# A change to a kernel

A Trainium2 kernel in raw Bass. Each change is traced through the code before it is run; then its result is given, and at the end why.

## The inputs

The reference program's inputs, by name, type and shape:

~~~text
L0_attn_x: float32 [16, 256, 128]
L0_attn_w_qkv: float32 [384, 128]
L0_attn_b_qkv: float32 [384]
L0_attn_w_proj: float32 [128, 128]
L0_attn_b_proj: float32 [128]
L0_attn_pos_independent: float32 [32, 2]
L0_ffn_Wqkv: float32 [6, 128, 3072]
L0_ffn_q_scale: float32 [6, 64]
L0_ffn_k_scale: float32 [6, 64]
L0_ffn_Wo: float32 [6, 1024, 128]
L0_ffn_ln_g: float32 [6, 128]
L0_ffn_ln_b: float32 [6, 128]
L0_ffn_W1: float32 [6, 128, 682]
L0_ffn_b1: float32 [6, 682]
L0_ffn_W2: float32 [6, 341, 128]
L0_ffn_b2: float32 [6, 128]
~~~

## The kernel

This version passes the check below. Parts that the changes do not touch are left out, as marked.

~~~python
from contextlib import ExitStack
import concourse.bass as bass
import numpy as np
from concourse import mybir
F32 = mybir.dt.float32
BF16 = mybir.dt.bfloat16
ALU = mybir.AluOpType
ACT = mybir.ActivationFunctionType
AX = mybir.AxisListType.X
P = 128
B, T, D = 16, 256, 128
TQ = T // P
H = 16
HD0 = D // H
STRIP = 32
HPC0 = P // STRIP
NC0 = H // HPC0
HD = 64
HPC = P // HD
NCH = H // HPC
L = 6
WIN = 32
FI = 341
FC = 3
WO_AT = {1: (0, 4), 2: (4, 5), 3: (5, 6), 4: (6, 8)}
KB = P + WIN
S0W = 3 * P
EPS = 1e-5
MASKED = -1e30
NORM_GUARD = 1e-24
SWAP = [(r + 16) % 32 for r in range(32)]
ORDER = [16 * a + r if r < 16 else HD // 2 + 16 * a + r - 16 for a in range(2) for r in range(32)]
C_ID, C_CAUSAL, C_LOCAL, C_COS, C_SIN, C_BLK, C_ONE, C_POS = 0, 128, 512, 832, 1344, 1856, 1984, 1985
C_N = C_POS + 2 * P
A_Q, A_K, A_V, A_P, A_N = 0, 512, 1024, 1152, 1280
V_BQ, V_BK, V_BV, V_BP, V_POS, V_N = 0, 4, 8, 9, 10, 11
WCH = 3 * P
WA_N = NCH * WCH + 4
F_O, F_1, F_2, F_V = 0, 1024, 1792, 2176
F_G, F_B, F_B1, F_B2 = F_V, F_V + 1, F_V + 2, F_V + 8
WF_N = F_V + 9
def sequence_kernel(nc, x, consts, toeplitz, hope_w, hope_v, attn_w, ffn_w, out):
    with ExitStack() as ctx:
        def sb(name, shape, dt=F32):
            return ctx.enter_context(nc.sbuf_tensor(name, shape, dt))
        def sem(name):
            return ctx.enter_context(nc.semaphore(name))
        stream = sb("stream", [P, B * T])
        skip = sb("skip", [P, B * T])
        cst = sb("cst", [P, C_N])
        toep = sb("toep", [P, 8 * S0W])
        hw = sb("hw", [P, A_N])
        hv = sb("hv", [P, V_N])
        wa = sb("wa", [P, WA_N])
        wf = sb("wf", [P, WF_N])
        identb = sb("identb", [P, P], BF16)
        causalb = sb("causalb", [P, S0W], BF16)
        localb = sb("localb", [P, 2 * KB], BF16)
        mean_w = sb("mean_w", [P, P])
        eps = sb("eps", [P, 1])
        hbias = sb("hbias", [P, 8])
        qh = sb("qh", [P, NC0, T])
        kh = sb("kh", [P, NC0, T])
        v0 = sb("v0", [P, TQ, H, HD0 + 1])
        nmax0 = sb("nmax0", [P, H, TQ])
        prob0 = sb("prob0", [P, 2, S0W])
        pt0 = sb("pt0", [P, 2, S0W])
        rec0 = sb("rec0", [P, TQ * H])
        ao0 = sb("ao0", [P, TQ, D])
        aot0 = sb("aot0", [P, T])
        dev = sb("dev", [P, T])
        dsq = sb("dsq", [P, T])
        logv = sb("logv", [P, T])
        rstd = sb("rstd", [P, T])
        xn = sb("xn", [P, T])
        xs = sb("xs", [P, T])
        cosw = sb("cosw", [P, 2 * T])
        sinw = sb("sinw", [P, 2 * T])
        sq = sb("sq", [P, 2 * T])
# ... lines 80 to 98 left out
        xm = sb("xm", [P, T])
        xs2 = sb("xs2", [P, T])
        fval = sb("fval", [P, FC, T])
        fgate = sb("fgate", [P, FC, T])
        fact = sb("fact", [P, FC, T])
        fh = sb("fh", [P, FC, T])
        total = sb("total", [P, 4, T * B // 4])
        def bank(name):
            return ctx.enter_context(nc.psum_tensor(name, [P, 512], F32))
        QK0, QK1, NV, S0, S1, TT, OO, FF = [bank(n) for n in ("QK0", "QK1", "NV", "S0", "S1", "TT", "OO", "FF")]
# ... lines 109 to 117 left out
        t0_done = sem("t0_done")
# ... lines 119 to 122 left out
        v_done = sem("v_done")
# ... lines 124 to 128 left out
        y_done = sem("y_done")
        fmean_done = sem("fmean_done")
        fvar_done = sem("fvar_done")
        w1_done = sem("w1_done")
        w2_done = sem("w2_done")
# ... lines 134 to 137 left out
        ln_ready = sem("ln_ready")
        k0_ready = sem("k0_ready")
        v0_ready = sem("v0_ready")
        max0_ready = sem("max0_ready")
        pt0_ready = sem("pt0_ready")
        rec0_ready = sem("rec0_ready")
        ao0_ready = sem("ao0_ready")
        x1_ready = sem("x1_ready")
        tables_ready = sem("tables_ready")
        xs_ready = sem("xs_ready")
        v_ready = sem("v_ready")
        qkc_ready = sem("qkc_ready")
        qkx_ready = sem("qkx_ready")
# ... lines 151 to 156 left out
        xm_ready = sem("xm_ready")
# ... lines 158 to 160 left out
        fxn_ready = sem("fxn_ready")
        fval_ready = sem("fval_ready")
        fh_ready = sem("fh_ready")
        xnew_ready = sem("xnew_ready")
# ... lines 165 to 180 left out
        fgate_ready = sem("fgate_ready")
        fact_ready = sem("fact_ready")
        qks_ready = sem("qks_ready")
        qkr_ready = sem("qkr_ready")
        kr_ready = sem("kr_ready")
        consts_in = sem("consts_in")
        hope_in = sem("hope_in")
        x_in = sem("x_in")
        wa_in = sem("wa_in")
        wf_in = sem("wf_in")
        out_in = sem("out_in")
        FIRST = 1
        block = ctx.enter_context(nc.Block())
        def slot(t, n):
            return t[:, bass.ds(n * T, T)]
        def present(p, lag, k0, k1):
            return k0 if p >= lag else k1
        def pipeline(eng, step, before_layer=None):
            with eng.Fori(0, L) as l:
                if before_layer:
                    before_layer(l)
                n0 = l * B
                for p in range(NCH):
                    step(n0, n0, 0, p, True, False, False)
                for p in range(NCH):
                    step(n0, n0 + 1, 1, p, True, True, False)
                with eng.Fori(2, B) as s:
                    for p in range(NCH):
                        step(n0, n0 + s, s, p, True, True, True)
                for p in range(NCH):
                    step(n0, n0 + B, B, p, False, True, True)
                step(n0, n0 + B + 1, B + 1, 0, False, False, True)
        @block.sync
        def _(sp):
            sp.dma_start(cst[:, :], consts).then_inc(consts_in, 16)
            sp.dma_start(hw[:, :], hope_w).then_inc(hope_in, 16)
            sp.dma_start(hv[:, :], hope_v).then_inc(hope_in, 16)
            sp.dma_start(toep[:, :], toeplitz).then_inc(hope_in, 16)
            for g in range(4):
                nb_ = B // 4
                sp.dma_start(stream[:, g * nb_ * T:(g + 1) * nb_ * T].rearrange("p (b t) -> p b t", t=T),
                             x[g * nb_:(g + 1) * nb_].rearrange("b p t -> p b t")).then_inc(x_in, 16)
            for l in range(L):
                sp.wait_ge(v_done, l * (B * NCH) + FIRST)
                sp.wait_ge(tables_ready, l + FIRST)
                sp.dma_start(wa[:, :], attn_w[l]).then_inc(wa_in, 16)
                sp.wait_ge(xnew_ready, l * B + FIRST)
                sp.dma_start(wf[:, :], ffn_w[l]).then_inc(wf_in, 16)
            for g in range(4):
                sp.wait_ge(total_ready, g + 1 + FIRST)
                sp.dma_start(out[g * 4:(g + 1) * 4].rearrange("b p t -> p b t"),
                             total[:, g, :].rearrange("p (b t) -> p b t", t=T)).then_inc(out_in, 16)
            sp.wait_ge(out_in, 64)
        @block.tensor
        def _(pe):
# ... lines 236 to 240 left out
            def norm_sums(src, k, b):
                pe.wait_ge(log_ready, b * 2 + k + FIRST)
                mm(FF[:, 0:T], mean_w[:, :], src, start=True, stop=True).then_inc(mean_done, 1)
                pe.wait_ge(dsq_ready, b * 2 + k + 1 + FIRST)
                mm(FF[:, 0:T], mean_w[:, :], dsq[:, :], start=True, stop=True).then_inc(var_done, 1)
# ... lines 246 to 255 left out
            with pe.Fori(0, B) as b:
# ... lines 257 to 320 left out
                mm(FF[:, 0:T], hw[:, A_P:A_P + P], aot0[:, :], start=True, stop=True).then_inc(y0_done, 1)
                pe.wait_ge(x1_ready, b + 1 + FIRST)
                norm_sums(slot(skip, b), 1, b)
            def step(n0, n, s, p, k0, k1, k2):
                G = n * NCH + p
                if p == 0 and k0 and not k1:
                    pe.wait_ge(wa_in, n0 + 16)
                if k0:
                    w, qk = p * WCH, (QK0, QK1)[p % 2]
                    if p == 0:
                        pe.wait_ge(xs_ready, n + 1 + FIRST)
                    pe.wait_ge(sq_ready, G - 1 + FIRST)
                    for i in range(2):
                        last = mm(qk[:, i * T:(i + 1) * T], wa[:, w + i * P:w + (i + 1) * P], xs[:, :],
                                  start=True, stop=True)
                    last.then_inc(qk_done, 1)
                    pe.wait_ge(guard_ready, G + FIRST)
                    for t in range(TQ):
                        last = mm(NV[:, t * P:(t + 1) * P], xs[:, t * P:(t + 1) * P],
                                  wa[:, w + 2 * P:w + 3 * P], start=True, stop=True)
                    last.then_inc(v_done, 1)
                if k2 and p == 0:
                    pe.wait_ge(fh_ready, n - 1 + FIRST)
                    for j in range(FC):
                        last = mm(FF[:, 0:T], wf[:, F_2 + j * P:F_2 + (j + 1) * P], fh[:, j, :],
                                  start=(j == 0), stop=(j == FC - 1))
                    last.then_inc(w2_done, 1)
                if k1:
                    if p == 1:
                        pe.wait_ge(wf_in, n0 + 16)
                        pe.wait_ge(xnew_ready, n - 1 + FIRST)
                    if p in WO_AT:
                        c0, c1 = WO_AT[p]
# ... lines 354 to 369 left out
                if k1 and p == 5:
                    pe.wait_ge(fdsq_ready, n + FIRST)
                    mm(FF[:, 0:T], mean_w[:, :], dsq[:, :], start=True, stop=True).then_inc(fvar_done, 1)
                if k1 and p == 6:
                    up(n, 1)
                if present(p, 2, k0, k1):
                    par = p % 2
                    pe.wait_ge(p_ready, G - 2 + FIRST)
# ... lines 378 to 399 left out
                        last = mm(o[:, i, :], pt[:, par, i * P:(i + 1) * P], vs[:, q4, 0, i, :],
                                  start=False, stop=(i == HPC - 1))
                    last.then_inc(pv_done, 1)
                if k0:
                    pe.wait_ge(sq_ready, G + 1 + FIRST)
                    pe.wait_ge(v_ready, G + 1 + FIRST)
                    mm(NV[:, 0:T], blk, sq[:, T:2 * T], start=True, stop=True)
                    for t in range(TQ):
# ... lines 408 to 420 left out
                    pe.wait_ge(xs2_ready, n + FIRST)
                    mm(FF[:, 0:T], mean_w[:, :], xs2[:, :], start=True, stop=True).then_inc(fmean_done, 1)
                if k1 and p == 5:
                    up(n, 0)
                if k1 and p == 6:
                    up(n, 2)
            def up(n, j):
                pe.wait_ge(fxn_ready, n + FIRST)
                if j:
                    pe.wait_ge(fval_ready, (n - 1) * FC + j + FIRST)
                for i in range(2):
                    w = F_1 + (2 * j + i) * P
                    last = mm(FF[:, i * T:(i + 1) * T], wf[:, w:w + P], xn[:, :], start=True, stop=True)
                last.then_inc(w1_done, 1)
            pipeline(pe, step)
        @block.vector
        def _(dve):
            v = nc.vector
            for own in (setup_ready, casts_ready, hbias_ready, dev_ready, ln_ready, k0_ready, v0_ready,
                        max0_ready, pt0_ready, rec0_ready, ao0_ready, x1_ready, tables_ready, xs_ready, v_ready,
                        qkc_ready, qkx_ready, guard_ready, max_ready, nb_ready, ptp_ready, rec_ready, ao_ready,
                        xm_ready, xs2_ready, fdev_ready, fnorm_ready, fxn_ready, fval_ready, fh_ready,
                        xnew_ready, total_ready):
# ... lines 444 to 446 left out
            v.memset(v0[:, :, :, :], 1.0)
            v.memset(vs[:, :, :, :, :], 1.0)
            v.memset(vp[:, :, :, :], 1.0)
            v.memset(xs[:, :], 0.0)
            v.memset(xs2[:, :], 0.0).then_inc(setup_ready, 1)
            dve.wait_ge(setup_ready, 1 + FIRST)
            dve.wait_ge(consts_in, 16)
# ... lines 454 to 463 left out
            def norm(src, dst, k, b):
                dve.wait_ge(mean_done, b * 2 + k + 1 + FIRST)
                dve.wait_ge(ln_ready, b * 2 + k + FIRST)
                v.tensor_tensor(dev[:, :], src, FF[:, 0:T], ALU.subtract).then_inc(dev_ready, 1)
                dve.wait_ge(rstd_ready, b * 2 + k + 1 + FIRST)
                v.tensor_tensor(dst, dev[:, :], rstd[:, :], ALU.mult).then_inc(ln_ready, 1)
# ... lines 470 to 506 left out
                v.scalar_tensor_tensor(slot(skip, b), FF[:, 0:T], hv[:, V_BP:V_BP + 1], slot(stream, b),
                                       ALU.add, ALU.add).then_inc(x1_ready, 1)
                norm(slot(skip, b), slot(stream, b), 1, b)
            def before_layer(l):
                dve.wait_ge(wa_in, l * 16 + 16)
                sc = NCH * WCH
                dve.wait_ge(qks_ready, l * (B * NCH) + FIRST)
                for i in range(2):
                    v.tensor_scalar(cosw[:, i * T:(i + 1) * T], cst[:, C_COS + i * T:C_COS + (i + 1) * T],
                                    wa[:, sc + 2 * i:sc + 2 * i + 1], None, ALU.mult)
                for i in range(2):
                    last = v.tensor_scalar(sinw[:, i * T:(i + 1) * T], cst[:, C_SIN + i * T:C_SIN + (i + 1) * T],
                                           wa[:, sc + 2 * i + 1:sc + 2 * i + 2], None, ALU.mult)
                last.then_inc(tables_ready, 1)
                dve.wait_ge(tables_ready, l + 1 + FIRST)
            def step(n0, n, s, p, k0, k1, k2):
                G = n * NCH + p
                if k0 and p == 0:
                    dve.wait_ge(v_done, G + FIRST)
                    dve.wait_ge(xnew_ready, n0 + FIRST)
                    src = slot(stream, s)
                    v.tensor_copy(xs[0:HD, :], src[0:HD, :])
                    v.tensor_copy(xs[HD:P, 1:T], src[HD:P, 0:T - 1]).then_inc(xs_ready, 1)
                if present(p, 1, k0, k1):
                    dve.wait_ge(n_done, G + FIRST)
                    dve.wait_ge(log2_ready, G - 1 + FIRST)
                    v.tensor_scalar(ng[:, :], NV[:, 0:T + 4], NORM_GUARD, None, ALU.max).then_inc(guard_ready, 1)
                if k1 and p == 5:
                    dve.wait_ge(fmean_done, n + FIRST)
                    v.tensor_tensor(dev[:, :], xs2[:, :], FF[:, 0:T], ALU.subtract).then_inc(fdev_ready, 1)
                if k1 and p == 6:
                    value(n, 0)
                if k1 and p == 7:
                    value(n, 2)
                if k0:
                    dve.wait_ge(qk_done, G + 1 + FIRST)
                    if p >= 2 or k1:
# ... lines 544 to 549 left out
                    if present(p, 5, k0, k1):
                        dve.wait_ge(pv_done, G - 4 + FIRST)
                    v.transpose(ptp[:, (p - 3) % 2, :, :], pb[0:WIN, (p - 3) % 2, :, 0:WIN]).then_inc(ptp_ready, 1)
                if k2 and p == 0:
                    dve.wait_ge(w2_done, n - 1 + FIRST)
                    v.scalar_tensor_tensor(slot(stream, s - 2), FF[:, 0:T], wf[:, F_B2:F_B2 + 1], xm[:, :],
                                           ALU.add, ALU.add).then_inc(xnew_ready, 1)
                if k0:
                    dve.wait_ge(v_done, G + 1 + FIRST)
                    nv = NV[:, 0:T].rearrange("p (t i e) -> p t i e", t=TQ, i=HPC)
                    v.tensor_copy(vs[:, p % 4, :, :, 0:HD], nv)
                    v.tensor_copy(vp[:, p % 4, :, 0:HD], nv[P - WIN:P, 0, :, :]).then_inc(v_ready, 1)
                if k1 and p == 4:
                    dve.wait_ge(y_done, n + FIRST)
                    dve.wait_ge(xnew_ready, n - 1 + FIRST)
                    v.tensor_tensor(xm[:, :], FF[:, 0:T], slot(stream, s - 1), ALU.add).then_inc(xm_ready, 1)
                    dve.wait_ge(xm_ready, n + FIRST)
                    v.tensor_copy(xs2[0:HD, :], xm[0:HD, :])
                    v.tensor_copy(xs2[HD:P, 1:T], xm[HD:P, 0:T - 1]).then_inc(xs2_ready, 1)
                if k1 and p == 5:
                    dve.wait_ge(frstd_ready, n + FIRST)
                    v.scalar_tensor_tensor(dev[:, :], dev[:, :], wf[:, F_G:F_G + 1], rstd[:, :], ALU.mult, ALU.mult)\
                        .then_inc(fnorm_ready, 1)
                    dve.wait_ge(fnorm_ready, n + FIRST)
                    v.tensor_scalar(xn[:, :], dev[:, :], wf[:, F_B:F_B + 1], None, ALU.add)\
                        .then_inc(fxn_ready, 1)
                if k1 and p == 6:
                    value(n, 1)
                if present(p, 2, k0, k1):
                    par = p % 2
                    dve.wait_ge(s_done, G - 1 + FIRST)
# ... lines 581 to 601 left out
                    v.tensor_tensor(ao[:, (p - 3) % 2, :, :].rearrange("p t (i e) -> p (t i) e", e=HD), o[:, :, 0:HD],
                                    rec[:, :].unsqueeze(2).to_broadcast([P, 4, HD]), ALU.mult)\
                        .then_inc(ao_ready, 1)
                if k1 and p == 7:
                    dve.wait_ge(fact_ready, n + FIRST)
                    dve.wait_ge(fval_ready, n * FC + FIRST)
                    v.tensor_tensor(fh[:, :, :], fval[:, :, :], fact[:, :, :], ALU.mult).then_inc(fh_ready, 1)
            def value(n, j):
                dve.wait_ge(fgate_ready, (n - 1) * FC + j + 1 + FIRST)
                v.tensor_scalar(fval[:, j, :], FF[:, 0:T], wf[:, F_B1 + 2 * j:F_B1 + 2 * j + 1], None, ALU.add)\
                    .then_inc(fval_ready, 1)
            dve.wait_ge(ln_ready, 2 * B + FIRST)
            pipeline(dve, step, before_layer)
            dve.wait_ge(xnew_ready, L * B + FIRST)
            for g in range(4):
                w = B * T // 4
                v.tensor_tensor(total[:, g, :], stream[:, g * w:(g + 1) * w], skip[:, g * w:(g + 1) * w], ALU.add)\
                    .then_inc(total_ready, 1)
        @block.scalar
        def _(act):
# ... lines 622 to 629 left out
            def norm(k, b):
                act.wait_ge(dev_ready, b * 2 + k + 1 + FIRST)
                a(dsq[:, :], dev[:, :], ACT.Square).then_inc(dsq_ready, 1)
                act.wait_ge(var_done, b * 2 + k + 1 + FIRST)
                a(logv[:, :], FF[:, 0:T], ACT.Ln, bias=eps[:, 0:1]).then_inc(log_ready, 1)
                act.wait_ge(log_ready, b * 2 + k + 1 + FIRST)
                a(rstd[:, :], logv[:, :], ACT.Exp, scale=-0.5).then_inc(rstd_ready, 1)
# ... lines 637 to 652 left out
                act.wait_ge(aot0_done, b + 1 + FIRST)
                a(aot0[:, :], NV[:, 0:T], ACT.Identity, bias=hv[:, V_BV:V_BV + 1]).then_inc(aot0_ready, 1)
                norm(1, b)
            def step(n0, n, s, p, k0, k1, k2):
                G = n * NCH + p
                if present(p, 1, k0, k1):
                    act.wait_ge(guard_ready, G + FIRST)
                    act.wait_ge(rn_ready, G - 1 + FIRST)
                    a(lg[:, :], ng[:, :], ACT.Ln).then_inc(log2_ready, 1)
                    act.wait_ge(log2_ready, G + FIRST)
                    if present(p, 3, k0, k1):
                        act.wait_ge(kr_ready, G - 2 + FIRST)
                        act.wait_ge(p_ready, G - 2 + FIRST)
                    a(rn[:, (p - 1) % 2, :], lg[:, :], ACT.Exp, scale=-0.5).then_inc(rn_ready, 1)
                if k1 and p == 5:
                    act.wait_ge(fdev_ready, n + FIRST)
                    a(dsq[:, :], dev[:, :], ACT.Square).then_inc(fdsq_ready, 1)
                if k1 and p == 6:
                    gate(n, 0)
                if k1 and p == 7:
                    gate(n, 2)
                if present(p, 3, k0, k1):
                    act.wait_ge(t_done, G - 2 + FIRST)
                    if present(p, 5, k0, k1):
                        act.wait_ge(pv_done, G - 4 + FIRST)
                    a(pt[:, (p - 3) % 2, :], TT[:, :], ACT.Copy).then_inc(pt_ready, 1)
                if k0:
                    act.wait_ge(qkx_ready, G + 1 + FIRST)
                    act.wait_ge(n_done, G + FIRST)
                    a(sq[:, :], (QK0, QK1)[p % 2][:, :], ACT.Square).then_inc(sq_ready, 1)
                if k1 and p == 5:
                    act.wait_ge(fvar_done, n + FIRST)
                    a(logv[:, :], FF[:, 0:T], ACT.Ln, bias=eps[:, 0:1]).then_inc(flog_ready, 1)
                    act.wait_ge(flog_ready, n + FIRST)
                    a(rstd[:, :], logv[:, :], ACT.Exp, scale=-0.5).then_inc(frstd_ready, 1)
                if k1 and p == 6:
                    gate(n, 1)
                if k1 and p == 7:
                    act.wait_ge(fgate_ready, n * FC + FIRST)
                    a(fact[:, :, :], fgate[:, :, :], ACT.Gelu).then_inc(fact_ready, 1)
                    nc.scalar.preload_act_table_set("natural_log_exp_and_others")
                if present(p, 2, k0, k1):
                    par = p % 2
                    act.wait_ge(nb_ready, G - 1 + FIRST)
                    if present(p, 4, k0, k1):
                        act.wait_ge(t_done, G - 3 + FIRST)
                        act.wait_ge(ptp_ready, G - 3 + FIRST)
                    for i, sc in enumerate((S0, S1)):
                        k, r = TQ * i, T + i
                        a(pa[:, par, i, :], sc[:, 0:P], ACT.Exp, bias=nb[:, par, k:k + 1],
                          scale=rn[:, par, r:r + 1])
                        k, r = k + 1, r + HPC
                        last = a(pb[:, par, i, :], sc[:, KB:2 * KB], ACT.Exp, bias=nb[:, par, k:k + 1],
                                 scale=rn[:, par, r:r + 1])
                    last.then_inc(p_ready, 1)
                if present(p, 4, k0, k1):
                    c = (p - 4) % NCH
                    act.wait_ge(aot_done, G - 3 + FIRST)
                    if c == 0 and k1:
                        act.wait_ge(y_done, n + FIRST)
                    a(aot[:, c, :], TT[:, 0:T], ACT.Copy).then_inc(aot_ready, 1)
            def gate(n, j):
                act.wait_ge(w1_done, (n - 1) * FC + j + 1 + FIRST)
                b1 = F_B1 + 2 * j + 1
                a(fgate[:, j, :], FF[:, T:2 * T], ACT.Identity, bias=wf[:, b1:b1 + 1]).then_inc(fgate_ready, 1)
            pipeline(act, step)
        @block.gpsimd
        def _(pool):
            g = nc.gpsimd
            for own in (qks_ready, qkr_ready, kr_ready):
                pool.sem_inc(own, FIRST)
            def step(n0, n, s, p, k0, k1, k2):
                G = n * NCH + p
                if present(p, 1, k0, k1):
                    par = (p - 1) % 2
                    pool.wait_ge(qkr_ready, G + FIRST)
                    pool.wait_ge(rn_ready, G + FIRST)
                    if present(p, 3, k0, k1):
                        pool.wait_ge(s_done, G - 2 + FIRST)
                    g.tensor_tensor(kr[:, par, :], qkr[:, par, T:2 * T], rn[:, par, 0:T], ALU.mult)\
                        .then_inc(kr_ready, 1)
                if k0:
                    par = p % 2
                    pool.wait_ge(qkx_ready, G + 1 + FIRST)
                    g.tensor_tensor(qks[:, par, :], qkx[:, par, :], sinw[:, :], ALU.mult).then_inc(qks_ready, 1)
                    pool.wait_ge(qks_ready, G + 1 + FIRST)
                    if p >= 2 or k1:
                        pool.wait_ge(s_done, G - 1 + FIRST)
                    g.tensor_tensor(qkr[:, par, :], qkc[:, par, :], qks[:, par, :], ALU.add).then_inc(qkr_ready, 1)
            pipeline(pool, step)
def constants():
    c = np.zeros((P, C_N), np.float32)
    c[:, C_ID:C_ID + P] = np.eye(P, dtype=np.float32)
# ... lines 746 to 764 left out
    for k, sc in enumerate((8.0 * scale, 1.0 / scale)):
        at = C_COS + k * T
        c[:, at:at + T] = np.tile((cos * sc).T[ORDER], (2, 1))
        at = C_SIN + k * T
        c[:, at:at + T] = np.tile((sin * sign * sc).T[ORDER], (2, 1))
# ... lines 770 to 788 left out
def kernel(**inputs):
# ... lines 790 to 799 left out
    for at, bt, k in ((A_Q, V_BQ, 0), (A_K, V_BK, 1)):
# ... lines 801 to 814 left out
    attn_w = np.zeros((L, P, WA_N), f)
    parts = np.stack([w[:, :, 0][..., order], w[:, :, 1][..., order], w[:, :, 2]], 3)
    attn_w[:, :, :NCH * WCH] = parts.reshape(L, D, NCH * WCH)
    for i, (nm, at) in enumerate((("q", order), ("q", partner), ("k", order), ("k", partner))):
        sc = g[f"L0_ffn_{nm}_scale"][:, at]
        attn_w[:, :HD, NCH * WCH + i] = sc
        attn_w[:, HD:, NCH * WCH + i] = sc
    ffn_w = np.zeros((L, P, WF_N), f)
# ... lines 823 to 841 left out
    for name, arr in (("x", x), ("consts", consts), ("toeplitz", toeplitz), ("hope_w", hope_w), ("hope_v", hope_v),
# ... lines 843 to 845 left out
        args.append(nc.dram_tensor(f"in_{name}", arr.shape, mybir.dt.from_np(arr.dtype), kind="ExternalInput").ap())
    args.append(nc.dram_tensor("out_y", (B, D, T), F32, kind="ExternalOutput").ap())
# ... lines 848 to 851 left out
~~~

## The check

Each version is built for the chip and then run in the instruction-level simulator with its race detector on. The run must end, and the outputs must be finite and agree with the reference within bounds. A version can fail by a data race, a semaphore race, a deadlock, NaN or inf, wrong values, a read of memory that it has not written, or a refusal by the build. The simulator fills memory that was never written with NaN and refuses most reads of bytes that still belong to an earlier tile.

## Change 1, to the kernel above

~~~diff
--- before.py
+++ after.py
@@ -4,6 +4,7 @@
 from concourse import mybir
 F32 = mybir.dt.float32
 BF16 = mybir.dt.bfloat16
+F32R = mybir.dt.float32r
 ALU = mybir.AluOpType
 ACT = mybir.ActivationFunctionType
 AX = mybir.AxisListType.X
@@ -22,7 +23,7 @@
 WIN = 32
 FI = 341
 FC = 3
-WO_AT = {1: (0, 4), 2: (4, 5), 3: (5, 6), 4: (6, 8)}
+WO_AT = {3: (0, 5), 4: (5, 8)}
 KB = P + WIN
 S0W = 3 * P
 EPS = 1e-5
@@ -36,9 +37,14 @@
 V_BQ, V_BK, V_BV, V_BP, V_POS, V_N = 0, 4, 8, 9, 10, 11
 WCH = 3 * P
 WA_N = NCH * WCH + 4
-F_O, F_1, F_2, F_V = 0, 1024, 1792, 2176
-F_G, F_B, F_B1, F_B2 = F_V, F_V + 1, F_V + 2, F_V + 8
-WF_N = F_V + 9
+F_O = 0
+F_1 = F_O + NCH * P
+F_G = F_1 + 2 * FC * P
+F_B = F_G + 1
+F_B1 = F_B + 1
+F_2 = F_B1 + 2 * FC
+F_B2 = F_2 + FC * P
+WF_N = F_B2 + 1
 def sequence_kernel(nc, x, consts, toeplitz, hope_w, hope_v, attn_w, ffn_w, out):
     with ExitStack() as ctx:
         def sb(name, shape, dt=F32):
@@ -48,8 +54,6 @@
         stream = sb("stream", [P, B * T])
         skip = sb("skip", [P, B * T])
         cst = sb("cst", [P, C_N])
-        toep = sb("toep", [P, 8 * S0W])
-        hw = sb("hw", [P, A_N])
         hv = sb("hv", [P, V_N])
         wa = sb("wa", [P, WA_N])
         wf = sb("wf", [P, WF_N])
@@ -58,22 +62,31 @@
         localb = sb("localb", [P, 2 * KB], BF16)
         mean_w = sb("mean_w", [P, P])
         eps = sb("eps", [P, 1])
-        hbias = sb("hbias", [P, 8])
-        qh = sb("qh", [P, NC0, T])
-        kh = sb("kh", [P, NC0, T])
-        v0 = sb("v0", [P, TQ, H, HD0 + 1])
-        nmax0 = sb("nmax0", [P, H, TQ])
-        prob0 = sb("prob0", [P, 2, S0W])
-        pt0 = sb("pt0", [P, 2, S0W])
-        rec0 = sb("rec0", [P, TQ * H])
-        ao0 = sb("ao0", [P, TQ, D])
-        aot0 = sb("aot0", [P, T])
         dev = sb("dev", [P, T])
         dsq = sb("dsq", [P, T])
         logv = sb("logv", [P, T])
         rstd = sb("rstd", [P, T])
         xn = sb("xn", [P, T])
-        xs = sb("xs", [P, T])
+        first = ExitStack()
+        def sb0(name, shape):
+            return first.enter_context(nc.sbuf_tensor(name, shape, F32))
+        toep = sb0("toep", [P, 8 * S0W])
+        hw = sb0("hw", [P, A_N])
+        hbias = sb0("hbias", [P, 8])
+        qh = sb0("qh", [P, NC0, T])
+        kh = sb0("kh", [P, NC0, T])
+        v0 = sb0("v0", [P, TQ, H, HD0 + 1])
+        nmax0 = sb0("nmax0", [P, H, TQ])
+        prob0 = sb0("prob0", [P, 2, S0W])
+        pt0 = sb0("pt0", [P, 2, S0W])
+        rec0 = sb0("rec0", [P, TQ * H])
+        ao0 = sb0("ao0", [P, TQ, D])
+        aot0 = sb0("aot0", [P, T])
+        first.close()
+        wh = sb("wh", [P, NCH * WCH], F32R)
+        wr = sb("wr", [P, NCH * WCH], F32R)
+        xh = sb("xh", [P, T], F32R)
+        xr = sb("xr", [P, T], F32R)
         cosw = sb("cosw", [P, 2 * T])
         sinw = sb("sinw", [P, 2 * T])
         sq = sb("sq", [P, 2 * T])
@@ -102,7 +115,6 @@
         fgate = sb("fgate", [P, FC, T])
         fact = sb("fact", [P, FC, T])
         fh = sb("fh", [P, FC, T])
-        total = sb("total", [P, 4, T * B // 4])
         def bank(name):
             return ctx.enter_context(nc.psum_tensor(name, [P, 512], F32))
         QK0, QK1, NV, S0, S1, TT, OO, FF = [bank(n) for n in ("QK0", "QK1", "NV", "S0", "S1", "TT", "OO", "FF")]
@@ -144,6 +156,9 @@
         ao0_ready = sem("ao0_ready")
         x1_ready = sem("x1_ready")
         tables_ready = sem("tables_ready")
+        split_ready = sem("split_ready")
+        high_ready = sem("high_ready")
+        xh_ready = sem("xh_ready")
         xs_ready = sem("xs_ready")
         v_ready = sem("v_ready")
         qkc_ready = sem("qkc_ready")
@@ -183,11 +198,14 @@
         qks_ready = sem("qks_ready")
         qkr_ready = sem("qkr_ready")
         kr_ready = sem("kr_ready")
+        sinw_ready = sem("sinw_ready")
         consts_in = sem("consts_in")
         hope_in = sem("hope_in")
         x_in = sem("x_in")
         wa_in = sem("wa_in")
-        wf_in = sem("wf_in")
+        wo_in = sem("wo_in")
+        w1_in = sem("w1_in")
+        w2_in = sem("w2_in")
         out_in = sem("out_in")
         FIRST = 1
         block = ctx.enter_context(nc.Block())
@@ -195,21 +213,33 @@
             return t[:, bass.ds(n * T, T)]
         def present(p, lag, k0, k1):
             return k0 if p >= lag else k1
-        def pipeline(eng, step, before_layer=None):
-            with eng.Fori(0, L) as l:
-                if before_layer:
-                    before_layer(l)
-                n0 = l * B
+        def pipeline(eng, step):
+            def sequence(l, s, k1, k2, role=None, more=True):
+                if role == "first":
+                    at = (0, B - 1, B - 2, 1)
+                elif role == "second":
+                    at = (1, 0, B - 1, 2)
+                elif role == "last":
+                    at = (B - 1, B - 2, B - 3, 0 if more else None)
+                else:
+                    at = (s, s - 1, s - 2, s + 1)
                 for p in range(NCH):
-                    step(n0, n0, 0, p, True, False, False)
-                for p in range(NCH):
-                    step(n0, n0 + 1, 1, p, True, True, False)
-                with eng.Fori(2, B) as s:
-                    for p in range(NCH):
-                        step(n0, n0 + s, s, p, True, True, True)
-                for p in range(NCH):
-                    step(n0, n0 + B, B, p, False, True, True)
-                step(n0, n0 + B + 1, B + 1, 0, False, False, True)
+                    step(l, l * B + s, at, p, True, k1, k2, role)
+            sequence(0, 0, False, False, "first")
+            sequence(0, 1, True, False, "second")
+            with eng.Fori(0, L - 1) as l:
+                with eng.Fori(2, B - 1) as s:
+                    sequence(l, s, True, True)
+                sequence(l, B - 1, True, True, "last")
+                sequence(l + 1, 0, True, True, "first")
+                sequence(l + 1, 1, True, True, "second")
+            with eng.Fori(2, B - 1) as s:
+                sequence(L - 1, s, True, True)
+            sequence(L - 1, B - 1, True, True, "last", more=False)
+            for p in range(NCH):
+                step(L - 1, L * B, (None, B - 1, B - 2, None), p, False, True, True, None)
+            for p in range(3):
+                step(L - 1, L * B + 1, (None, None, B - 1, None), p, False, False, True, None)
         @block.sync
         def _(sp):
             sp.dma_start(cst[:, :], consts).then_inc(consts_in, 16)
@@ -220,16 +250,29 @@
                 nb_ = B // 4
                 sp.dma_start(stream[:, g * nb_ * T:(g + 1) * nb_ * T].rearrange("p (b t) -> p b t", t=T),
                              x[g * nb_:(g + 1) * nb_].rearrange("b p t -> p b t")).then_inc(x_in, 16)
-            for l in range(L):
-                sp.wait_ge(v_done, l * (B * NCH) + FIRST)
+            sp.dma_start(wa[:, :], attn_w[0]).then_inc(wa_in, 16)
+            sp.dma_start(wf[:, F_O:F_1], ffn_w[0, :, F_O:F_1]).then_inc(wo_in, 16)
+            sp.dma_start(wf[:, F_1:F_2], ffn_w[0, :, F_1:F_2]).then_inc(w1_in, 16)
+            sp.dma_start(wf[:, F_2:WF_N], ffn_w[0, :, F_2:WF_N]).then_inc(w2_in, 16)
+            for l in range(1, L):
+                sp.wait_ge(split_ready, l * NCH + FIRST)
                 sp.wait_ge(tables_ready, l + FIRST)
+                sp.wait_ge(sinw_ready, l + FIRST)
                 sp.dma_start(wa[:, :], attn_w[l]).then_inc(wa_in, 16)
+                sp.wait_ge(y_done, l * B + FIRST)
+                sp.dma_start(wf[:, F_O:F_1], ffn_w[l, :, F_O:F_1]).then_inc(wo_in, 16)
+                sp.wait_ge(w1_done, l * B * FC + FIRST)
+                sp.wait_ge(fxn_ready, l * B + FIRST)
+                sp.wait_ge(fgate_ready, l * B * FC + FIRST)
+                sp.wait_ge(fval_ready, l * B * FC + FIRST)
+                sp.dma_start(wf[:, F_1:F_2], ffn_w[l, :, F_1:F_2]).then_inc(w1_in, 16)
+                sp.wait_ge(w2_done, l * B + FIRST)
                 sp.wait_ge(xnew_ready, l * B + FIRST)
-                sp.dma_start(wf[:, :], ffn_w[l]).then_inc(wf_in, 16)
+                sp.dma_start(wf[:, F_2:WF_N], ffn_w[l, :, F_2:WF_N]).then_inc(w2_in, 16)
             for g in range(4):
                 sp.wait_ge(total_ready, g + 1 + FIRST)
                 sp.dma_start(out[g * 4:(g + 1) * 4].rearrange("b p t -> p b t"),
-                             total[:, g, :].rearrange("p (b t) -> p b t", t=T)).then_inc(out_in, 16)
+                             skip[:, g * 4 * T:(g + 1) * 4 * T].rearrange("p (b t) -> p b t", t=T)).then_inc(out_in, 16)
             sp.wait_ge(out_in, 64)
         @block.tensor
         def _(pe):
@@ -321,33 +364,34 @@
                 mm(FF[:, 0:T], hw[:, A_P:A_P + P], aot0[:, :], start=True, stop=True).then_inc(y0_done, 1)
                 pe.wait_ge(x1_ready, b + 1 + FIRST)
                 norm_sums(slot(skip, b), 1, b)
-            def step(n0, n, s, p, k0, k1, k2):
+            def step(l, n, at, p, k0, k1, k2, role):
                 G = n * NCH + p
-                if p == 0 and k0 and not k1:
-                    pe.wait_ge(wa_in, n0 + 16)
                 if k0:
                     w, qk = p * WCH, (QK0, QK1)[p % 2]
+                    if role == "first":
+                        pe.wait_ge(split_ready, l * NCH + p + 1 + FIRST)
                     if p == 0:
                         pe.wait_ge(xs_ready, n + 1 + FIRST)
                     pe.wait_ge(sq_ready, G - 1 + FIRST)
                     for i in range(2):
-                        last = mm(qk[:, i * T:(i + 1) * T], wa[:, w + i * P:w + (i + 1) * P], xs[:, :],
-                                  start=True, stop=True)
+                        c = w + i * P
+                        o = qk[:, i * T:(i + 1) * T]
+                        mm(o, wr[:, c:c + P], xh[:, :], start=True, stop=False)
+                        mm(o, wh[:, c:c + P], xr[:, :], start=False, stop=False)
+                        last = mm(o, wh[:, c:c + P], xh[:, :], start=False, stop=True)
                     last.then_inc(qk_done, 1)
                     pe.wait_ge(guard_ready, G + FIRST)
                     for t in range(TQ):
-                        last = mm(NV[:, t * P:(t + 1) * P], xs[:, t * P:(t + 1) * P],
-                                  wa[:, w + 2 * P:w + 3 * P], start=True, stop=True)
+                        c = w + 2 * P
+                        o, ts = NV[:, t * P:(t + 1) * P], slice(t * P, (t + 1) * P)
+                        mm(o, xr[:, ts], wh[:, c:c + P], start=True, stop=False)
+                        mm(o, xh[:, ts], wr[:, c:c + P], start=False, stop=False)
+                        last = mm(o, xh[:, ts], wh[:, c:c + P], start=False, stop=True)
                     last.then_inc(v_done, 1)
-                if k2 and p == 0:
-                    pe.wait_ge(fh_ready, n - 1 + FIRST)
-                    for j in range(FC):
-                        last = mm(FF[:, 0:T], wf[:, F_2 + j * P:F_2 + (j + 1) * P], fh[:, j, :],
-                                  start=(j == 0), stop=(j == FC - 1))
-                    last.then_inc(w2_done, 1)
                 if k1:
-                    if p == 1:
-                        pe.wait_ge(wf_in, n0 + 16)
+                    if p == 3:
+                        if role == "second":
+                            pe.wait_ge(wo_in, l * 16 + 16)
                         pe.wait_ge(xnew_ready, n - 1 + FIRST)
                     if p in WO_AT:
                         c0, c1 = WO_AT[p]
@@ -370,8 +414,6 @@
                 if k1 and p == 5:
                     pe.wait_ge(fdsq_ready, n + FIRST)
                     mm(FF[:, 0:T], mean_w[:, :], dsq[:, :], start=True, stop=True).then_inc(fvar_done, 1)
-                if k1 and p == 6:
-                    up(n, 1)
                 if present(p, 2, k0, k1):
                     par = p % 2
                     pe.wait_ge(p_ready, G - 2 + FIRST)
@@ -400,6 +442,14 @@
                         last = mm(o[:, i, :], pt[:, par, i * P:(i + 1) * P], vs[:, q4, 0, i, :],
                                   start=False, stop=(i == HPC - 1))
                     last.then_inc(pv_done, 1)
+                if k1 and p in (6, 7):
+                    up(n, p - 5)
+                if k2 and p == 1:
+                    pe.wait_ge(fh_ready, n - 1 + FIRST)
+                    for j in range(FC):
+                        last = mm(FF[:, 0:T], wf[:, F_2 + j * P:F_2 + (j + 1) * P], fh[:, j, :],
+                                  start=(j == 0), stop=(j == FC - 1))
+                    last.then_inc(w2_done, 1)
                 if k0:
                     pe.wait_ge(sq_ready, G + 1 + FIRST)
                     pe.wait_ge(v_ready, G + 1 + FIRST)
@@ -421,9 +471,11 @@
                     pe.wait_ge(xs2_ready, n + FIRST)
                     mm(FF[:, 0:T], mean_w[:, :], xs2[:, :], start=True, stop=True).then_inc(fmean_done, 1)
                 if k1 and p == 5:
+                    if role == "second":
+                        pe.wait_ge(w1_in, l * 16 + 16)
                     up(n, 0)
-                if k1 and p == 6:
-                    up(n, 2)
+                if role == "second" and p == 7:
+                    pe.wait_ge(w2_in, l * 16 + 16)
             def up(n, j):
                 pe.wait_ge(fxn_ready, n + FIRST)
                 if j:
@@ -437,7 +489,8 @@
         def _(dve):
             v = nc.vector
             for own in (setup_ready, casts_ready, hbias_ready, dev_ready, ln_ready, k0_ready, v0_ready,
-                        max0_ready, pt0_ready, rec0_ready, ao0_ready, x1_ready, tables_ready, xs_ready, v_ready,
+                        max0_ready, pt0_ready, rec0_ready, ao0_ready, x1_ready, tables_ready, split_ready, high_ready,
+                        xh_ready, xs_ready, v_ready,
                         qkc_ready, qkx_ready, guard_ready, max_ready, nb_ready, ptp_ready, rec_ready, ao_ready,
                         xm_ready, xs2_ready, fdev_ready, fnorm_ready, fxn_ready, fval_ready, fh_ready,
                         xnew_ready, total_ready):
@@ -447,7 +500,6 @@
             v.memset(v0[:, :, :, :], 1.0)
             v.memset(vs[:, :, :, :, :], 1.0)
             v.memset(vp[:, :, :, :], 1.0)
-            v.memset(xs[:, :], 0.0)
             v.memset(xs2[:, :], 0.0).then_inc(setup_ready, 1)
             dve.wait_ge(setup_ready, 1 + FIRST)
             dve.wait_ge(consts_in, 16)
@@ -507,26 +559,28 @@
                 v.scalar_tensor_tensor(slot(skip, b), FF[:, 0:T], hv[:, V_BP:V_BP + 1], slot(stream, b),
                                        ALU.add, ALU.add).then_inc(x1_ready, 1)
                 norm(slot(skip, b), slot(stream, b), 1, b)
-            def before_layer(l):
-                dve.wait_ge(wa_in, l * 16 + 16)
-                sc = NCH * WCH
-                dve.wait_ge(qks_ready, l * (B * NCH) + FIRST)
-                for i in range(2):
-                    v.tensor_scalar(cosw[:, i * T:(i + 1) * T], cst[:, C_COS + i * T:C_COS + (i + 1) * T],
-                                    wa[:, sc + 2 * i:sc + 2 * i + 1], None, ALU.mult)
-                for i in range(2):
-                    last = v.tensor_scalar(sinw[:, i * T:(i + 1) * T], cst[:, C_SIN + i * T:C_SIN + (i + 1) * T],
-                                           wa[:, sc + 2 * i + 1:sc + 2 * i + 2], None, ALU.mult)
-                last.then_inc(tables_ready, 1)
-                dve.wait_ge(tables_ready, l + 1 + FIRST)
-            def step(n0, n, s, p, k0, k1, k2):
+            def split(k, c):
+                ws = slice(c * WCH, (c + 1) * WCH)
+                v.tensor_copy(wh[:, ws], wa[:, ws]).then_inc(high_ready, 1)
+                dve.wait_ge(high_ready, k + 1 + FIRST)
+                v.tensor_tensor(wr[:, ws], wa[:, ws], wh[:, ws], ALU.subtract).then_inc(split_ready, 1)
+            def shift(n, src):
+                v.tensor_copy(xh[0:HD, :], src[0:HD, :])
+                v.tensor_copy(xh[HD:P, 1:T], src[HD:P, 0:T - 1]).then_inc(xh_ready, 1)
+                dve.wait_ge(xh_ready, n + 2 + FIRST)
+                v.tensor_tensor(xr[0:HD, :], src[0:HD, :], xh[0:HD, :], ALU.subtract)
+                v.tensor_tensor(xr[HD:P, 1:T], src[HD:P, 0:T - 1], xh[HD:P, 1:T], ALU.subtract)\
+                    .then_inc(xs_ready, 1)
+            def step(l, n, at, p, k0, k1, k2, role):
                 G = n * NCH + p
-                if k0 and p == 0:
-                    dve.wait_ge(v_done, G + FIRST)
-                    dve.wait_ge(xnew_ready, n0 + FIRST)
-                    src = slot(stream, s)
-                    v.tensor_copy(xs[0:HD, :], src[0:HD, :])
-                    v.tensor_copy(xs[HD:P, 1:T], src[HD:P, 0:T - 1]).then_inc(xs_ready, 1)
+                if role == "first" and p == 0:
+                    dve.wait_ge(wa_in, l * 16 + 16)
+                    sc = NCH * WCH
+                    for i in range(2):
+                        last = v.tensor_scalar(cosw[:, i * T:(i + 1) * T], cst[:, C_COS + i * T:C_COS + (i + 1) * T],
+                                               wa[:, sc + 2 * i:sc + 2 * i + 1], None, ALU.mult)
+                    last.then_inc(tables_ready, 1)
+                    dve.wait_ge(tables_ready, l + 1 + FIRST)
                 if present(p, 1, k0, k1):
                     dve.wait_ge(n_done, G + FIRST)
                     dve.wait_ge(log2_ready, G - 1 + FIRST)
@@ -534,10 +588,19 @@
                 if k1 and p == 5:
                     dve.wait_ge(fmean_done, n + FIRST)
                     v.tensor_tensor(dev[:, :], xs2[:, :], FF[:, 0:T], ALU.subtract).then_inc(fdev_ready, 1)
-                if k1 and p == 6:
-                    value(n, 0)
-                if k1 and p == 7:
-                    value(n, 2)
+                if k1 and p in (6, 7):
+                    value(n - 1, p - 6)
+                if k2 and p == 0:
+                    value(n - 2, 2)
+                if k2 and p == 1:
+                    dve.wait_ge(fact_ready, n - 1 + FIRST)
+                    dve.wait_ge(fval_ready, (n - 1) * FC + FIRST)
+                    dve.wait_ge(w2_done, n - 2 + FIRST)
+                    v.tensor_tensor(fh[:, :, :], fval[:, :, :], fact[:, :, :], ALU.mult).then_inc(fh_ready, 1)
+                if k2 and p == 2:
+                    dve.wait_ge(w2_done, n - 1 + FIRST)
+                    v.scalar_tensor_tensor(slot(stream, at[2]), FF[:, 0:T], wf[:, F_B2:F_B2 + 1], xm[:, :],
+                                           ALU.add, ALU.add).then_inc(xnew_ready, 1)
                 if k0:
                     dve.wait_ge(qk_done, G + 1 + FIRST)
                     if p >= 2 or k1:
@@ -550,31 +613,33 @@
                     if present(p, 5, k0, k1):
                         dve.wait_ge(pv_done, G - 4 + FIRST)
                     v.transpose(ptp[:, (p - 3) % 2, :, :], pb[0:WIN, (p - 3) % 2, :, 0:WIN]).then_inc(ptp_ready, 1)
-                if k2 and p == 0:
-                    dve.wait_ge(w2_done, n - 1 + FIRST)
-                    v.scalar_tensor_tensor(slot(stream, s - 2), FF[:, 0:T], wf[:, F_B2:F_B2 + 1], xm[:, :],
-                                           ALU.add, ALU.add).then_inc(xnew_ready, 1)
                 if k0:
                     dve.wait_ge(v_done, G + 1 + FIRST)
                     nv = NV[:, 0:T].rearrange("p (t i e) -> p t i e", t=TQ, i=HPC)
                     v.tensor_copy(vs[:, p % 4, :, :, 0:HD], nv)
                     v.tensor_copy(vp[:, p % 4, :, 0:HD], nv[P - WIN:P, 0, :, :]).then_inc(v_ready, 1)
+                    if p == NCH - 1 and at[3] is not None:
+                        shift(n + 1, slot(stream, at[3]))
+                    if role == "last" and at[3] is not None:
+                        if p == 0:
+                            dve.wait_ge(wa_in, l * 16 + 32)
+                        split((l + 1) * NCH + p, p)
                 if k1 and p == 4:
                     dve.wait_ge(y_done, n + FIRST)
                     dve.wait_ge(xnew_ready, n - 1 + FIRST)
-                    v.tensor_tensor(xm[:, :], FF[:, 0:T], slot(stream, s - 1), ALU.add).then_inc(xm_ready, 1)
+                    v.tensor_tensor(xm[:, :], FF[:, 0:T], slot(stream, at[1]), ALU.add).then_inc(xm_ready, 1)
                     dve.wait_ge(xm_ready, n + FIRST)
                     v.tensor_copy(xs2[0:HD, :], xm[0:HD, :])
                     v.tensor_copy(xs2[HD:P, 1:T], xm[HD:P, 0:T - 1]).then_inc(xs2_ready, 1)
                 if k1 and p == 5:
+                    if role == "second":
+                        dve.wait_ge(w1_in, l * 16 + 16)
                     dve.wait_ge(frstd_ready, n + FIRST)
                     v.scalar_tensor_tensor(dev[:, :], dev[:, :], wf[:, F_G:F_G + 1], rstd[:, :], ALU.mult, ALU.mult)\
                         .then_inc(fnorm_ready, 1)
                     dve.wait_ge(fnorm_ready, n + FIRST)
                     v.tensor_scalar(xn[:, :], dev[:, :], wf[:, F_B:F_B + 1], None, ALU.add)\
                         .then_inc(fxn_ready, 1)
-                if k1 and p == 6:
-                    value(n, 1)
                 if present(p, 2, k0, k1):
                     par = p % 2
                     dve.wait_ge(s_done, G - 1 + FIRST)
@@ -602,20 +667,28 @@
                     v.tensor_tensor(ao[:, (p - 3) % 2, :, :].rearrange("p t (i e) -> p (t i) e", e=HD), o[:, :, 0:HD],
                                     rec[:, :].unsqueeze(2).to_broadcast([P, 4, HD]), ALU.mult)\
                         .then_inc(ao_ready, 1)
-                if k1 and p == 7:
-                    dve.wait_ge(fact_ready, n + FIRST)
-                    dve.wait_ge(fval_ready, n * FC + FIRST)
-                    v.tensor_tensor(fh[:, :, :], fval[:, :, :], fact[:, :, :], ALU.mult).then_inc(fh_ready, 1)
-            def value(n, j):
-                dve.wait_ge(fgate_ready, (n - 1) * FC + j + 1 + FIRST)
+                if role == "second" and p == 7:
+                    dve.wait_ge(w2_in, l * 16 + 16)
+            def value(m, j):
+                dve.wait_ge(fgate_ready, m * FC + j + 1 + FIRST)
+                if j == 0:
+                    dve.wait_ge(fh_ready, m + FIRST)
                 v.tensor_scalar(fval[:, j, :], FF[:, 0:T], wf[:, F_B1 + 2 * j:F_B1 + 2 * j + 1], None, ALU.add)\
                     .then_inc(fval_ready, 1)
             dve.wait_ge(ln_ready, 2 * B + FIRST)
-            pipeline(dve, step, before_layer)
+            v.tensor_scalar(xh[:, 0:1], cst[:, C_ONE:C_ONE + 1], 0.0, None, ALU.mult)
+            v.tensor_scalar(xr[:, 0:1], cst[:, C_ONE:C_ONE + 1], 0.0, None, ALU.mult).then_inc(xh_ready, 1)
+            dve.wait_ge(xh_ready, 1 + FIRST)
+            dve.wait_ge(wa_in, 16)
+            for c in range(NCH):
+                split(c, c)
+            shift(0, slot(stream, 0))
+            pipeline(dve, step)
             dve.wait_ge(xnew_ready, L * B + FIRST)
             for g in range(4):
                 w = B * T // 4
-                v.tensor_tensor(total[:, g, :], stream[:, g * w:(g + 1) * w], skip[:, g * w:(g + 1) * w], ALU.add)\
+                v.tensor_tensor(skip[:, g * w:(g + 1) * w], stream[:, g * w:(g + 1) * w], skip[:, g * w:(g + 1) * w],
+                                ALU.add)\
                     .then_inc(total_ready, 1)
         @block.scalar
         def _(act):
@@ -653,7 +726,7 @@
                 act.wait_ge(aot0_done, b + 1 + FIRST)
                 a(aot0[:, :], NV[:, 0:T], ACT.Identity, bias=hv[:, V_BV:V_BV + 1]).then_inc(aot0_ready, 1)
                 norm(1, b)
-            def step(n0, n, s, p, k0, k1, k2):
+            def step(l, n, at, p, k0, k1, k2, role):
                 G = n * NCH + p
                 if present(p, 1, k0, k1):
                     act.wait_ge(guard_ready, G + FIRST)
@@ -667,10 +740,12 @@
                 if k1 and p == 5:
                     act.wait_ge(fdev_ready, n + FIRST)
                     a(dsq[:, :], dev[:, :], ACT.Square).then_inc(fdsq_ready, 1)
-                if k1 and p == 6:
-                    gate(n, 0)
-                if k1 and p == 7:
-                    gate(n, 2)
+                if k1 and p in (6, 7):
+                    if role == "second" and p == 6:
+                        act.wait_ge(w1_in, l * 16 + 16)
+                    gate(n - 1, p - 6)
+                if k2 and p == 0:
+                    gate(n - 2, 2)
                 if present(p, 3, k0, k1):
                     act.wait_ge(t_done, G - 2 + FIRST)
                     if present(p, 5, k0, k1):
@@ -685,10 +760,9 @@
                     a(logv[:, :], FF[:, 0:T], ACT.Ln, bias=eps[:, 0:1]).then_inc(flog_ready, 1)
                     act.wait_ge(flog_ready, n + FIRST)
                     a(rstd[:, :], logv[:, :], ACT.Exp, scale=-0.5).then_inc(frstd_ready, 1)
-                if k1 and p == 6:
-                    gate(n, 1)
-                if k1 and p == 7:
-                    act.wait_ge(fgate_ready, n * FC + FIRST)
+                if k2 and p == 0:
+                    act.wait_ge(fgate_ready, (n - 1) * FC + FIRST)
+                    act.wait_ge(fh_ready, n - 2 + FIRST)
                     a(fact[:, :, :], fgate[:, :, :], ACT.Gelu).then_inc(fact_ready, 1)
                     nc.scalar.preload_act_table_set("natural_log_exp_and_others")
                 if present(p, 2, k0, k1):
@@ -711,18 +785,28 @@
                     if c == 0 and k1:
                         act.wait_ge(y_done, n + FIRST)
                     a(aot[:, c, :], TT[:, 0:T], ACT.Copy).then_inc(aot_ready, 1)
-            def gate(n, j):
-                act.wait_ge(w1_done, (n - 1) * FC + j + 1 + FIRST)
+            def gate(m, j):
+                act.wait_ge(w1_done, m * FC + j + 1 + FIRST)
+                if j == 0:
+                    act.wait_ge(fact_ready, m + FIRST)
                 b1 = F_B1 + 2 * j + 1
                 a(fgate[:, j, :], FF[:, T:2 * T], ACT.Identity, bias=wf[:, b1:b1 + 1]).then_inc(fgate_ready, 1)
             pipeline(act, step)
         @block.gpsimd
         def _(pool):
             g = nc.gpsimd
-            for own in (qks_ready, qkr_ready, kr_ready):
+            for own in (qks_ready, qkr_ready, kr_ready, sinw_ready):
                 pool.sem_inc(own, FIRST)
-            def step(n0, n, s, p, k0, k1, k2):
+            def step(l, n, at, p, k0, k1, k2, role):
                 G = n * NCH + p
+                if role == "first" and p == 0:
+                    pool.wait_ge(wa_in, l * 16 + 16)
+                    sc = NCH * WCH
+                    for i in range(2):
+                        last = g.tensor_tensor(sinw[:, i * T:(i + 1) * T], cst[:, C_SIN + i * T:C_SIN + (i + 1) * T],
+                                               wa[:, sc + 2 * i + 1:sc + 2 * i + 2].to_broadcast([P, T]), ALU.mult)
+                    last.then_inc(sinw_ready, 1)
+                    pool.wait_ge(sinw_ready, l + 1 + FIRST)
                 if present(p, 1, k0, k1):
                     par = (p - 1) % 2
                     pool.wait_ge(qkr_ready, G + FIRST)
~~~

### Trace

1. The diff, hunk by hunk.
 - Constants: adds `F32R`; `WO_AT` becomes {3: (0, 5), 4: (5, 8)}; `wf` is laid out as F_O, F_1, F_G, F_B, F_B1, F_2, F_B2.
 - SBUF: `toep` through `aot0` move to an `ExitStack` named `first`, closed before `wh`, `wr`, `xh`, `xr`, `cosw`, `sinw`, `sq` and later tensors are allocated. `xs` and `total` go.
 - Semaphores: adds split_ready, high_ready, xh_ready, sinw_ready, wo_in, w1_in, w2_in; drops wf_in.
 - `pipeline`: layers are overlapped through `sequence` and its roles.
 - SP: layer 0 weights load with no wait; later layers load in parts; outputs leave from `skip`.
 - PE: three-term float32r products; `up` and the F_2 matmuls move.
 - DVE: `split` and `shift` are new; `value`, `fh`, `xnew` move; `before_layer` goes; the final sum lands in `skip`.
 - ACT: `gate` and Gelu move.
 - Pool: now writes `sinw`, guarded by wa_in.

2. `wf` layout. F_1 = 8*128 = 1024, F_G = 1024 + 768 = 1792, F_B = 1793, F_B1 = 1794, F_2 = 1800, F_B2 = 2184, WF_N = 2185. The old WF_N was 2176 + 9 = 2185, so the sizes agree. The host fill is left out, in `kernel`.

3. Aliased region. Bytes per partition, counted from the end of `xn`:
 - First phase: toep 0–12288, hw to 17408, hbias to 17440, qh to 21536, kh to 25632, v0 (2*16*9*4 = 1152) to 26784, nmax0 to 26912, prob0 to 29984, pt0 to 33056, rec0 to 33184, ao0 to 34208, aot0 to 35232.
 - After the close: wh 0–12288, wr to 24576, xh to 25600, xr to 26624, cosw to 28672, sinw 28672–30720, sq to 32768, then tensors on left-out lines.
 All sizes are multiples of 32, so small alignment padding does not shift them. `sinw` therefore shares bytes with the tail of `prob0` and the head of `pt0`. Each new writer needs an order after the first phase.

4. DVE writers of the region. `xh`, `xr`, `wh`, `wr` are first written after `dve.wait_ge(ln_ready, 2 * B + FIRST)`. The last norm follows `y0_done`, which follows the last read of `hw` and `aot0`, and the earlier attention stages feed that chain. `cosw` is written later on the same queue. These writers are placed after the first phase.

5. ACT and PE. `sq` is written after `act.wait_ge(qkx_ready, G + 1 + FIRST)`, which comes from DVE inside the pipeline, so after ln_ready. PE starts layer 0 with `pe.wait_ge(split_ready, l * NCH + p + 1 + FIRST)`, also after it. Both close.

6. Pool. Its block is printed in full: three (now four) `sem_inc` calls, then `pipeline(pool, step)`. The first step is l = 0, p = 0, role "first", and its opening lines are `pool.wait_ge(wa_in, l * 16 + 16)`, then `g.tensor_tensor(sinw[:, i * T:(i + 1) * T], cst[...], wa[...]...)`. At l = 0 the wait is wa_in >= 16. Which event raises it?

7. SP issues `sp.dma_start(wa[:, :], attn_w[0]).then_inc(wa_in, 16)` directly after the loads of cst, hw, hv, toep and x, with no wait ahead of it. The removed code wrote `sinw` on DVE after the first phase. So wa_in reaches 16 while the first phase, 16 sequences of attention and two norms each, has barely begun.

8. Does another wait hold Pool back? `qkr_ready`, `rn_ready` and `qkx_ready` come only after the `sinw` write, in program order. `sinw_ready` is Pool's own. Nothing ties the write to ln_ready or to any first-phase event. Pool writes bytes 28672–30720 at about the time `wa` lands, while `prob0` and `pt0` are written and read by other engines for b = 0 to 15. The Trainium skill's architecture page says engines run in parallel, ordered only by semaphores, and that unsynchronised access to the same memory is a hazard. The exact access lines of the first phase are left out, but `pt0_ready` and the loop over b show these buffers in use throughout it.

9. A second consequence: those early `sinw` values would then be overwritten by first-phase probabilities, so layer 0 would rotate with wrong sines. That follows the same missing order.

10. The same instruction reads `cst`. Pool never waits on `consts_in`; it waits only for a later DMA on the same SP queue. The Trainium skill's DMA page says completion is not FIFO per issuing engine, and only the first DMA's own full count means its data landed. That read too is unordered with the write of `cst`.

11. Remaining handshakes, briefly.
 - `wa` reload: SP waits split_ready l*8, tables_ready l, sinw_ready l. At l = 1 that is 8 splits, one cosw and one sinw, all readers of layer 0. DVE in role "last" waits wa_in l*16+32 = 32 at l = 0, met by that load, which needs nothing from "last". No cycle.
 - `split` in "last" overwrites chunk p after v_done G+1, so PE's use of that chunk at n = 15 is finished.
 - `wo`: y_done 16 arrives at n = 16, p = 4; PE asks at n = 17, p = 3. `w1`: w1_done 48 at n = 16, p = 7, and fgate and fval 48 at n = 17, p = 0; asked at n = 17, p = 5. `w2`: xnew_ready 16 at n = 17, p = 2; asked at p = 7. All are met in time.
 - FF bank: `up(n, 0)` at p = 5, gate and value 0 at p = 6; `up(n, 1)` waits fval; `up(n, 2)` at p = 7; value 2 at the next p = 0; fh at p = 1, then the F_2 matmuls, which wait fh_ready; xnew at p = 2; WO at p = 3 waits xnew_ready n-1. The chain closes, each gate preceding its value through fgate_ready.
 - `shift(0)` waits xh_ready 2, and the zeroing plus its own increment give 2; middle n gives n + 2. Closed.
 - Final `skip` sum: elementwise in place, then total_ready gates the DMA.

12. Legality: `wh` and `xh` are written as float32r by DVE, and the products pair float32r with float32r. Pool touches only SBUF. Space shrinks by `total` (16384 B), by `xs` and by the sharing. No refusal is visible from the printed lines.

13. Weighing: no printed wait orders the layer 0 `sinw` write on Pool against the `prob0`/`pt0` accesses, and its `cst` read lacks an order against the constants DMA. Both appear near the start on every schedule, before any output value could be compared. The forecast is a data race.

Verdict before the run: it fails with a data race (chance of passing: 4 in 100).

### Result

The version failed with a data race.

~~~text
RaceCondition: Single-core race (core 0)
WRITE(pt0) without proper synchronization with prior op WRITE(sinw) which is Pool instruction #7, but this WRITE is only synchronized with Pool instructions through #4.
Prior Instruction I-8511 :  PL TensorTensor out=[dt.float32@sinw_set+256:[[512, 128], [1, 256]]] in=[dt.float32@cst_set+1600:[[2241, 128], [1, 256]], dt.float32@wa_set+3075:[[3076, 128], [0, 256]]] op=AluOpType.mult  update:S[sinw_ready]++1
Current Instruction I-4052 : DVE TensorCopy wait:S[t0_done]>=R[DVE_tmp_4041] out=[dt.float32@pt0_set:[[768, 128], [1, 384]]] in=[dt.float32@TT_set:[[512, 128], [1, 384]]]  update:S[pt0_ready]++1
~~~

## Trying a fix

Step 8 found this: `sinw`, Pool instruction #7, shares bytes with `pt0`, whose DVE write is synchronised with Pool only through #4. Pool needs the last first-phase count, `2 * B + FIRST` of `ln_ready`, once before its pipeline. Waiting on `consts_in` mends step 10's `cst` read.

~~~diff
--- before.py
+++ after.py
@@ -824,4 +824,6 @@
                         pool.wait_ge(s_done, G - 1 + FIRST)
                     g.tensor_tensor(qkr[:, par, :], qkc[:, par, :], qks[:, par, :], ALU.add).then_inc(qkr_ready, 1)
+            pool.wait_ge(consts_in, 16)
+            pool.wait_ge(ln_ready, 2 * B + FIRST)
             pipeline(pool, step)
 def constants():
~~~

The final `ln_ready` increment follows the last attention output and both norms, so Pool's first `sinw` write comes after the uses of `prob0` and `pt0`. DVE reaches that count without Pool, so no cycle arises, and no later increment disturbs it. The main risk is a second fault hidden until now: an early memset overlapping first-phase storage on left-out lines, or a count in the overlapped layers. The traced handshakes favour a pass. Chance of passing: 80 in 100.

The patched version passed the check.

The patched version passes in the simulator and was not run on a chip. The `ln_ready` wait cures the fault and gives up only the overlap of the first `sinw` write with the first phase. The `consts_in` wait was not tested alone and adds no order: `ln_ready` comes from DVE after its own `dve.wait_ge(consts_in, 16)`. That the final count follows every use of `prob0` and `pt0` rests partly on left-out lines.

## Why change 1 failed

The deciding rule is the one on the Trainium skill's architecture page: engines run in parallel and are ordered only by semaphores. Before the change the buffers were separate, and DVE wrote `sinw` behind `dve.wait_ge(ln_ready, 2 * B + FIRST)`. A chip would be harmed too, since either engine's data can be overwritten. Wrong values were not run.

The trace in hindsight. Steps 6 to 8 decided it, on the byte map of step 3, which recounts exactly. Step 10, repeated in step 13, claimed too much. Step 7's "barely begun" is a timing guess, which the verdict does not need. Step 8 rested partly on left-out first-phase lines; the message bears it out with a DVE write of `pt0`.

Step 10 called the `cst` read unordered. The message does not report it, although the named Pool instruction made that read before the reported write. The page that step 10 cites warns of a later load on fewer engines. It gives a 128-partition tile, as both loads are, all 16 engines, and each engine's increment lands only after its earlier writes. The read was not run alone. The pass supports step 11's counts in the simulator only.

To carry over. When a change lets later tensors reuse the bytes of freed ones, list every engine and DMA that writes the new tensors and find, for each, the wait that follows the last use of the old. A writer moved to another engine does not bring its old queue's wait along.
